# A change to a kernel

A Trainium2 kernel in raw Bass. Each change is traced through the code before it is run; then its result is given, and at the end why.

## The inputs

From the reference program:

~~~python
kernel_name = 'mk_sandwich_d2_jaxref_r8_255d4e'
~~~

The reference program's inputs, by name, type and shape:

~~~text
L0_attn_hidden_states: float32 [2, 1024, 256]
L0_attn_slope_rate: float32 [16, 1, 1]
L0_attn_w_qkv: float32 [6144, 256]
L0_attn_w_gate: float32 [2048, 256]
L0_attn_w_out: float32 [256, 2048]
L0_attn_norm_w: float32 [2048]
L0_ffn_gate_w: float32 [16, 256]
L0_ffn_w_gate_up: float32 [16, 256, 352]
L0_ffn_w_down: float32 [16, 176, 256]
L0_ffn_shared_gate_up: float32 [256, 704]
L0_ffn_shared_down: float32 [352, 256]
L1_attn_Wq: float32 [256, 256]
L1_attn_bq: float32 [256]
L1_attn_Wk: float32 [256, 32]
L1_attn_bk: float32 [32]
L1_attn_Wv: float32 [256, 32]
L1_attn_bv: float32 [32]
L1_attn_Wo: float32 [256, 256]
L1_attn_bo: float32 [256]
L1_ffn_w_gate_up: float32 [2048, 256]
L1_ffn_w_down: float32 [256, 1024]
~~~

## The kernel

This version passes the check below. Parts that the changes do not touch are left out, as marked.

~~~python
import math
import numpy as np
import concourse.bass as bass
from concourse import mybir
from concourse.alu_op_type import AluOpType as ALU
from contextlib import ExitStack
F32 = mybir.dt.float32
F32R = mybir.dt.float32r
BF16, F16 = mybir.dt.bfloat16, mybir.dt.float16
I32 = mybir.dt.int32
ACT = mybir.ActivationFunctionType
AX = mybir.AxisListType
P = 128
BATCH, SEQ, HID = 2, 1024, 256
TOK = BATCH * SEQ
TT = TOK // P
KT = HID // P
SEG = 512
# ... lines 19 to 26 left out
def three_passes(nc, out, lhs, rhs, first=True, last=True, skip=False):
# ... lines 28 to 34 left out
class Scope:
    def __init__(self, nc, name):
        self.nc, self.name, self.stack, self.sems = nc, name, ExitStack(), []
        self.row, self.row_names, self.row_used = None, (), 0
# ... lines 39 to 53 left out
    def sb(self, name, shape, dt=F32):
        if name in self.row_names:
            first, self.row_used = self.row_used, self.row_used + math.prod(shape[1:])
            part = self.row[:, first:self.row_used]
            if len(shape) == 4:
                part = part.rearrange("p (a b c) -> p a b c", a=shape[1], b=shape[2])
            return part
        return self.stack.enter_context(self.nc.sbuf_tensor(f"{self.name}_{name}", shape, dt))
    def banks(self, n, first=0):
        return [self.stack.enter_context(self.nc.psum_tensor(f"{self.name}_bank{i}", [P, SEG], F32)) for i in range(n)]
    def sem(self, name):
        self.sems.append(self.stack.enter_context(self.nc.semaphore(f"{self.name}_{name}")))
        return self.sems[-1]
class Chain:
    def __init__(self, eng, sem, base=0):
        self.eng, self.sem, self.base, self.n = eng, sem, base, 0
# ... lines 70 to 77 left out
class Decays:
    def __init__(self, c, keep):
        self.keep = keep
        self.slopes, self.neg, self.cols = c.sb("slopes", [P, NH]), c.sb("neg", [P, NH]), c.sb("cols", [P, 1])
        self.ages, self.rows = c.sb("ages", [P, P]), c.sb("rows", [P, P])
        self.mask, self.query = c.sb("decay_mask", [P, NH, P]), c.sb("query_decay", [P, NH, P])
        self.key, self.chunk = c.sb("key_decay", [P, NH]), c.sb("chunk_decay", [P, NH])
        self.slopes_in, self.numbered, self.ready, self.exps, self.masked = (c.sem(n) for n in ("slopes_in", "numbered", "ready", "exps", "masked"))
# ... lines 86 to 118 left out
class Norms:
    ROUNDS = SEGS + 2
    def __init__(self, c, keep, tag, y, banks, z_all=None, pool_from=SEGS + 1):
        self.pool_from, self.added, self.z_y_ready = pool_from, c.sem(f"{tag}_added"), c.sem(f"{tag}_z_y")
        self.keep, self.y, self.banks, self.z_all, self.odd_banks = keep, y, banks, z_all, None
        sb = lambda n, shape, dt=F32: c.sb(f"{tag}_{n}", shape, dt)
        self.stats, self.mean_var = sb("stats", [P, 2 * TPS, 6]), sb("mean_var", [P, 2 * TPS, 2])
        self.spread, self.root, self.scale, self.shift = (sb(n, [P, 2 * TPS]) for n in ("spread", "root", "scale", "shift"))
        self.z_one = sb("z_x", [P, TPS, HID]) if z_all is None else None
        self.spread_ready, self.root_ready, self.affine_ready, self.z_x_ready, self.turned, self.high, self.low = (
            c.sem(f"{tag}_{n}") for n in ("spread", "root", "affine", "z_x", "turned", "high", "low"))
        self.first = 0 if y is not None else 1
        self.z_x_dve = c.sem(f"{tag}_z_x_dve")
        if y is not None:
            self.power, self.powered = sb("power", [P, TPS]), c.sem(f"{tag}_powered")
            kinds = "yx"
            self.late_stats, self.late_mean_var = ({k: sb(f"{n}_{k}", [P, TPS, w]) for k in kinds} for n, w in (("late_stats", 6), ("late_mean_var", 2)))
            self.late_spread, self.late_square = ({k: sb(f"{n}_{k}", [P, TPS]) for k in kinds} for n in ("late_spread", "late_square"))
            self.late_scale, self.late_shift = ({k: sb(f"{n}_{k}", [P, SEGS, TPS]) for k in kinds} for n in ("late_scale", "late_shift"))
            self.late_known, self.late_root, self.late_affine = ({k: c.sem(f"{tag}_{n}_{k}") for k in kinds} for n in ("known", "late_root", "late_affine"))
# ... lines 139 to 146 left out
    def dve_round(self, dve, chain, r, y_wait=None, split=True):
# ... lines 148 to 187 left out
    def dve_late_stats(self, dve, chain, k, n, y_wait=None):
# ... lines 189 to 206 left out
    def dve_late_affine(self, dve, chain, k, n, by_act=False):
# ... lines 208 to 264 left out
    def dve_low(self, dve, g):
        for k in range(KT):
            dve.wait_ge(self.high, KT * g + k + 1)
            at = slice(g * SEG, (g + 1) * SEG)
            dve.tensor_tensor(self.keep.xT_lo[:, k, at], self.pair(g)[k][:], self.keep.xT_hi[:, k, at].bitcast(F32),
                              ALU.subtract).then_inc(self.low, 1)
# ... lines 271 to 281 left out
    def act_high(self, act, g):
        for k in range(KT):
            act.wait_ge(self.turned, KT * g + k + 1)
            act.activation(self.keep.xT_hi[:, k, g * SEG:(g + 1) * SEG], self.pair(g)[k][:], ACT.Copy).then_inc(self.high, 1)
# ... lines 286 to 293 left out
    def pe_turn(self, pe, g):
        pe.wait_ge(self.z_x_ready, g + 1)
        for k in range(KT):
            before = 1 if self.odd_banks is None else 2
# ... lines 298 to 304 left out
class AttentionOutput:
    def __init__(self, c, keep, y):
        self.keep, self.y = keep, y
        keep.more = c.sb("more", [P, 2048])
        keep.expert_down = c.row[0:IH, :].rearrange("p (e n f) -> p e n f", e=NE, n=2)
        self.ones = c.sb("ones", [P, 2])
        self.spread, self.root, self.factor = (c.sb(n, [P, TT]) for n in ("spread", "root", "factor"))
        self.ones_ready, self.sums, self.spread_ready, self.root_ready, self.factor_ready, self.back, self.y_ready = (
            c.sem(n) for n in ("ones", "sums", "spread", "root", "factor", "back", "y_ready"))
# ... lines 314 to 352 left out
        for half in range(2):
# ... lines 354 to 360 left out
        for half in range(2):
# ... lines 362 to 366 left out
def linear_attention(nc, keep, x, slope, w_pairs, wout_pairs, norm_w, output, after):
    with Scope(nc, "lin") as c:
        raw = c.sb("raw", [P, KT, 1024])
        w_hi, w_lo = c.sb("w_hi", [P, KT, 1024], F32R), c.sb("w_lo", [P, KT, 1024], F32R)
# ... lines 371 to 380 left out
        bank = c.banks(8)
        sem = c.sem
        raw_in, raw_out_in, norm_sem = sem("raw_in"), sem("raw_out_in"), sem("norm_in")
        w_hi_done, w_lo_done, wo_done, wo_hi_done = sem("w_hi"), sem("w_lo"), sem("wo"), sem("wo_hi")
        q_mm, k_mm, v_mm, g_mm, t_mm, s_mm, d_mm, o_mm, w_mm = (sem(n + "_mm") for n in "qkvgtsdow")
# ... lines 386 to 400 left out
        def pe_pass(pe, hp, first, last_pass=False):
# ... lines 402 to 526 left out
        HALVES = (slice(0, 512), slice(512, 1024))
# ... lines 528 to 623 left out
        def dve_split_half(dve, hp, n):
            dve.wait_ge(w_hi_done, 2 * hp + 1 + n)
            half = HALVES[n]
# ... lines 627 to 635 left out
        def dve_pass(dve, hp, first, last, chain, norms_chain=None):
# ... lines 637 to 703 left out
        def pool_pass(pool, hp, first, last=False):
# ... lines 705 to 802 left out
    keep.x = c.sb("x", [P, TT, HID])
    keep.xT_hi = c.sb("xT_hi", [P, KT, TOK], F32R)
    keep.xT_lo = c.sb("xT_lo", [P, KT, TOK], F32R)
    keep.ident = c.sb("ident", [P, P])
# ... lines 807 to 814 left out
class Affine:
    def __init__(self, c, tag, used):
        sb = lambda n, shape, dt=F32: c.sb(f"{tag}_{n}", shape, dt)
        self.stats, self.mean_var = sb("stats", [P, TPS, 6]), sb("mean_var", [P, TPS, 2])
        self.var, self.scale, self.shift, self.t = (sb(n, [P, TPS]) for n in ("var", "scale", "shift", "t"))
        self.stats_ready, self.ready, self.spread_ready, self.root_ready = (c.sem(f"{tag}_{n}") for n in ("stats", "affine", "spread", "root"))
        self.used, self.power, self.powered = used, sb("power", [P, TPS]), c.sem(f"{tag}_powered")
    def statistics(self, dve, chain, tiles, g, half):
        js = (2 * half, 2 * half + 1)
        for j in js:
            chain.step(dve.bn_stats(self.stats[:, j, :], tiles[:, j, :]))
        chain.wait()
        for j in js:
            if g and j == 0:
                dve.wait_ge(self.ready, g)
            dve.bn_aggr(self.mean_var[:, j, :], self.stats[:, j, :]).then_inc(self.stats_ready, 1)
# ... lines 831 to 839 left out
    def scale_and_shift(self, eng, chain, g):
        eng.wait_ge(self.stats_ready, TPS * (g + 1))
        chain.step(eng.tensor_scalar(self.t[:], self.mean_var[:, :, 0], -1.0, None, ALU.mult))
        chain.link(eng.tensor_scalar(self.var[:], self.mean_var[:, :, 1], LN_EPS, None, ALU.add))
        if g:
            eng.wait_ge(self.used, g)
        eng.wait_ge(self.powered, 1)
        chain.link(eng.tensor_tensor(self.scale[:], self.var[:], self.power[:], ALU.pow))
        eng.tensor_tensor(self.shift[:], self.t[:], self.scale[:], ALU.mult).then_inc(self.ready, 1)
class AddNorm:
    def __init__(self, c, keep, tag, y, z=None, added=None):
        self.x, self.y = keep.x, y
        self.z = c.sb(f"{tag}_z", [P, TPS, HID])[:] if z is None else z
        self.z_ready, self.added = c.sem(f"{tag}_z"), added or c.sem(f"{tag}_added")
        self.affine = Affine(c, tag, self.z_ready)
    def statistics(self, dve, chain, g, half):
        self.affine.statistics(dve, chain, self.y[:, g * TPS:(g + 1) * TPS, :], g, half)
# ... lines 857 to 921 left out
class TurnNorm:
    def __init__(self, c, keep, tag, z):
        self.keep, self.banks, self.z = keep, None, z
        self.z_ready, self.turned, self.high, self.low = (c.sem(f"{tag}_{n}") for n in ("z", "turned", "high", "low"))
        self.affine = Affine(c, tag, self.z_ready)
    def statistics(self, dve, chain, g, half):
        self.affine.statistics(dve, chain, self.keep.x[:, g * TPS:(g + 1) * TPS, :], g, half)
    def act_apply(self, act, g):
        act.wait_ge(self.affine.ready, g + 1)
        if g:
            act.wait_ge(self.turned, KT * g)
        apply(act, self.z, self.keep.x[:, g * TPS:(g + 1) * TPS, :], self.affine).then_inc(self.z_ready, 1)
    def pe_turn(self, pe, g):
        pe.wait_ge(self.z_ready, g + 1)
        for k in range(KT):
            if g:
                pe.wait_ge(self.low, KT * (g - 1) + k + 1)
            for j in range(TPS):
                last = pe.transpose(self.banks[k][:, j * P:(j + 1) * P], self.z[:, j, k * P:(k + 1) * P], self.keep.ident[:])
            last.then_inc(self.turned, 1)
    def act_high(self, act, g):
        for k in range(KT):
            act.wait_ge(self.turned, KT * g + k + 1)
            act.activation(self.keep.xT_hi[:, k, g * SEG:(g + 1) * SEG], self.banks[k][:], ACT.Copy).then_inc(self.high, 1)
    def dve_low(self, dve, g):
        for k in range(KT):
            dve.wait_ge(self.high, KT * g + k + 1)
            at = slice(g * SEG, (g + 1) * SEG)
            dve.tensor_tensor(self.keep.xT_lo[:, k, at], self.banks[k][:], self.keep.xT_hi[:, k, at].bitcast(F32),
                              ALU.subtract).then_inc(self.low, 1)
class Fetched:
    def __init__(self, c, widths, up, down):
        self.widths = widths
        self.raw = up.rearrange("p (k n) -> p k n", k=KT)
        self.raw_d = down.rearrange("p (j f) -> p j f", f=HID)
        self.up_in, self.down_in = c.sem("up_in"), c.sem("down_in")
    def load(self, sp, w_up, w_down):
        for f in range(KT):
            sp.dma_start(self.raw[:, f, :], w_up[f * P:(f + 1) * P, :]).then_inc(self.up_in, DMA)
        for j, w in enumerate(self.widths):
# ... lines 962 to 969 stand in the diff
        if self.whole_down:
            self.loaded = c.sb("loaded", [P, n_up + J * HID + LOADED_PAD])
# ... lines 972 to 983 stand in the diff
        self.starts = [sum(widths[:j]) for j in range(self.J)]
        J, W = self.J, self.W
        self.weights = w = weights or SwigluWeights(c, widths)
        self.split_before = False
        self.parts = {g: (g * TPS, TPS) for g in range(SEGS)}
# ... lines 989 to 996 stand in the diff
            c.sem(n) for n in ("g_mm", "u_mm", "down_mm", "silu", "product", "rounded", "h", "y"))
# ... lines 998 to 1018 stand in the diff
        for i, cols in enumerate(self.columns(j)):
            pool.wait_ge(self.up_hi, 2 * j + i + 1)
            pool.tensor_tensor(self.w_lo[:, :, cols], self.raw[:, :, cols], self.w_hi[:, :, cols].bitcast(F32), ALU.subtract).then_inc(self.up_lo, 1)
    def pe_up_first(self, pe, norms):
        w, (toks, wide) = self.widths[0], self.tokens(0)
        parts = list(enumerate(zip(self.columns(0), (self.bank[0], self.bank[2]), (self.g_mm, self.u_mm))))
        pe.wait_ge(norms.high, KT)
        for i, (cols, to, _) in parts:
            pe.wait_ge(self.up_hi, i + 1)
            for f in range(KT):
                pe.matmul(to[0:w, wide], self.w_hi[:, f, cols], self.keep.xT_hi[:, f, toks], start=f == 0, stop=False)
        for i, (cols, to, _) in parts:
            pe.wait_ge(self.up_lo, i + 1)
            for f in range(KT):
                pe.matmul(to[0:w, wide], self.w_lo[:, f, cols], self.keep.xT_hi[:, f, toks], start=False, stop=False)
        for i, (cols, to, sem) in parts:
            for f in range(KT):
                pe.wait_ge(norms.low, f + 1)
# ... lines 1037 to 1039 left out
        first, count = self.parts[g]
        return slice(first * P, (first + count) * P), slice(0, count * P)
    def act_step(self, act, g, j):
        n, w = (g - self.start) * self.J + j, self.widths[j]
        b = n % 2
        _, wide = self.tokens(g)
        act.wait_ge(self.g_mm, n + 1)
        if n >= 2:
            act.wait_ge(self.product_sb, n - 1)
        act.activation(self.silu[0:w, b, wide], self.bank[b][0:w, wide], ACT.Silu).then_inc(self.silu_sb, 1)
    def act_output(self, act, g):
        act.wait_ge(self.down_mm, (g - self.start + 1) * self.J)
        first, count = self.parts[g]
# ... lines 1053 to 1057 left out
        _, wide = self.tokens(g)
# ... lines 1059 to 1071 left out
        _, wide = self.tokens(g)
# ... lines 1073 to 1077 left out
    def pe_up(self, pe, g, j):
# ... lines 1079 to 1083 left out
        if g == self.start and not self.split_before:
            for i, (cols, to, sem) in enumerate(zip(self.columns(j), (self.bank[b], self.bank[2 + b]), (self.g_mm, self.u_mm))):
                pe.wait_ge(self.up_hi, 2 * j + i + 1)
                for f in range(KT):
                    w_hi = self.w_hi[:, f, cols]
# ... lines 1089 to 1095 left out
        for cols, to, sem in zip(self.columns(j), (self.bank[b], self.bank[2 + b]), (self.g_mm, self.u_mm)):
# ... lines 1097 to 1100 left out
    def pe_down(self, pe, g, j):
# ... lines 1102 to 1111 left out
        first, count = self.parts[g]
        h_hi, h_lo, d_hi, d_lo = self.h_hi[0:w, b], self.h_lo[0:w, b], self.d_hi[0:w, j, :], self.d_lo[0:w, j, :]
# ... lines 1114 to 1124 left out
    def pe_down_whole(self, pe, g, j):
        n, w = (g - self.start) * self.J + j, self.widths[j]
        first, count = self.parts[g]
        if n == 0 and not self.split_before:
            pe.wait_ge(self.down_in, self.J * DMA)
        pe.wait_ge(self.product_sb, n + 1)
        for t in range(count):
            to = self.bank[4 + (first + t) % TPS // 2][:, t % 2 * HID:(t % 2 + 1) * HID]
            last = pe.matmul(to, self.h[0:w, n % 2, t * P:(t + 1) * P], self.raw_d[0:w, j, :],
                             start=j == 0 and t % 2 == 0, stop=j == self.J - 1, skip_group_check=True)
# ... lines 1135 to 1144 stand in the diff
        after = AddNorm(c, keep, "after", y, None, keep.last_added)
        own, pool_own, stored = keep.ffn_own, c.sem("pool_own"), keep.stored
        J = net.J
        last_tiles = [bank[5][:, i * HID:(i + 1) * HID] for i in range(2)]
        begun = c.sb("begun", [P, 1])
        with nc.Block() as block:
            @block.sync
            def _(sp):
                sp.wait_ge(keep.ffn_ready, 1)
                for g in range(SEGS):
                    sp.wait_ge(after.added, g + 1)
# ... lines 1156 to 1158 left out
                sp.wait_ge(after.added, SEGS + 1)
# ... lines 1160 to 1162 left out
            def _(pool):
                chain = Chain(pool, pool_own)
                pool.memset(begun[:], 0.0).then_inc(keep.ffn_ready, 1)
                pool.memset(after.affine.power[:], -0.5).then_inc(after.affine.powered, 1)
                before.affine.scale_and_shift(pool, chain, 1)
                before.add(pool, 1)
                for g in range(SEGS):
# ... lines 1170 to 1174 left out
                    if g + 2 < SEGS:
                        before.affine.scale_and_shift(pool, chain, g + 2)
                        before.add(pool, g + 2)
                after.pool_scale_first(pool)
            @block.vector
# ... lines 1180 to 1195 stand in the diff
                        if 2 <= j < 4 and g:
                            dve.wait_ge(net.y_sb, 2 * g)
                            after.statistics(dve, chain, g - 1, j - 2)
                        if j == 4 + late and g + 1 < SEGS:
                            turn.dve_low(dve, g + 1)
# ... lines 1201 to 1210 left out
                dve.wait_ge(net.down_mm, (SEGS + 1) * J)
                after.dve_statistics_last(dve, chain, last_tiles)
                after.dve_spread_half(dve, LAST, 1)
                after.dve_finish_last(dve, chain, LAST, last_tiles)
# ... lines 1215 to 1228 stand in the diff
                            if j == 2 + late:
                                turn.act_apply(act, g + 1)
                            if j == 3 + late:
                                turn.act_high(act, g + 1)
                        if j == (4 if g < LAST else J - 1) and g:
# ... lines 1234 to 1242 left out
                act.wait_ge(after.affine.powered, 1)
                act.activation(after.affine.t[:, 0:2], after.affine.power[:, 0:2], ACT.Sqrt, scale=-1.0)
                after.act_root_second(act)
                act.wait_ge(after.added, SEGS + 2)
                act.dma_start(out[:, TT - 1, :], keep.x[:, TT - 1, :]).then_inc(stored, DMA)
            @block.tensor
            def _(pe):
                pe.wait_ge(keep.ffn_ready, 1)
# ... lines 1251 to 1257 stand in the diff
                        if j == (3 + LATE if g == 0 else 3) and g + 1 < SEGS:
                            turn.pe_turn(pe, g + 1)
                for j in range(J):
                    net.pe_up(pe, SEGS, j)
                    n = SEGS * J + j - 2
# ... lines 1263 to 1273 left out
class Router:
    def __init__(self, nc, c, keep, banks, place, dead):
        self.nc, self.keep = nc, keep
# ... lines 1277 to 1295 left out
        self.before, self.every = c.sb("before", [P, P], BF16), c.sb("every", [P, P], BF16)
# ... lines 1297 to 1311 left out
        self.gate_in, self.gate_hi, self.gate_lo, self.made, self.logits_high_mm, self.logits_mm = (
            c.sem(n) for n in ("gate_in", "gate_hi", "gate_lo", "made", "logits_high_mm", "logits_mm"))
        self.score_in, self.shifted, self.exps, self.chosen_ready, self.ranks = (
            c.sem(n) for n in ("score_in", "shifted", "exps", "chosen_ready", "ranks"))
# ... lines 1316 to 1319 left out
    def pool_constants(self, pool):
        made, upto, before = self.made, self.upto, self.before
# ... lines 1322 to 1425 left out
        chosen, every, bank = self.chosen, self.every, self.ranks_bank
# ... lines 1427 to 1468 left out
class Experts:
# ... lines 1470 to 1472 left out
    def __init__(self, c, keep, net, banks, tokens_x, sorted_y, tiles_ready, copies):
        self.keep, self.bank, self.tokens_x, self.sorted_y = keep, banks, tokens_x, sorted_y
# ... lines 1475 to 1480 left out
        self.silu = tiles(flat(net.silu), 2 * KT * P, 2, INNER)
# ... lines 1482 to 1511 left out
        N, X, keep, bank = self.N, self.X, self.keep, self.bank
# ... lines 1513 to 1578 left out
        N, bank, keep = self.N, self.bank, self.keep
# ... lines 1580 to 1607 left out
        N, X, bank, keep = self.N, self.X, self.bank, self.keep
# ... lines 1609 to 1641 left out
    keep.route = y, output, norms, w_up, w_down, gate_w, expert_up
def experts(nc, keep, expert_down, tokens_x, sorted_y):
    y, output, norms, w_up, w_down, gate_w, expert_up = keep.route
    with Scope(nc, "route") as c:
        bank = c.banks(8)
        normed = norms.z_all
        keep.spare = c.sb("spare", [P, TPS, HID])[:]
        norms.banks, norms.odd_banks = bank[6:8], bank[2:4]
        net = Swiglu(nc, c, keep, y, bank, SHARED, weights=keep.shared)
# ... lines 1651 to 1655 left out
        J = net.J
# ... lines 1657 to 1789 left out
    keep.ffn_own = c.sem("ffn_own")
    keep.weight1, keep.weight2 = c.sb("weight1", [P, TT]), c.sb("weight2", [P, TT])
    keep.slots = c.sb("slots", [P, 2, TT], I32)
    keep.slot1, keep.slot2 = (keep.slots[:, b, :] for b in range(2))
    keep.expert_of = c.sb("expert_of", [PARTS, SLOT_TILES], I32)
    keep.slot_token = c.sb("slot_token", [P, SLOT_TILES], I32)
    keep.arrived = [c.sem(f"arrived{t}") for t in range(TT)]
    keep.xs_in = [c.sem(f"xs_in{b}") for b in range(4)]
    keep.k_moved = [c.sem(f"k_moved{b}") for b in range(BATCH)]
    keep.ffn_ready = c.sem("ffn_ready")
    keep.stored, keep.last_added = c.sem("stored"), c.sem("last_added")
    keep.k_zero, keep.v_zero, keep.v_one = c.sem("k_zero"), c.sem("v_zero"), c.sem("v_one")
# ... lines 1802 to 1805 left out
WH, WD, WG, WIN = 16, 16, 2, 32
REP = WH // WG
STEP = WIN // 2
USED = SEQ // WIN * STEP + STEP
WPAIRS = SEQ // WIN // 2
GD = WG * WD
RR = REP // 4
class WindowWeights:
    def __init__(self, c):
        sb = c.sb
        self.wq, self.wq_hi, self.wq_lo = sb("wq", [P, KT, HID]), sb("wq_hi", [P, KT, HID], F32R), sb("wq_lo", [P, KT, HID], F32R)
        self.wkv, self.wkv_hi, self.wkv_lo = sb("wkv", [P, KT, P]), sb("wkv_hi", [P, KT, P], F32R), sb("wkv_lo", [P, KT, P], F32R)
        self.wo, self.bo = sb("wo", [P, RR, HID]), sb("bo", [P, HID])
        self.bq, self.bkv = sb("bq", [P, RR]), sb("bkv", [2 * GD, 1])
        self.zero, self.arrived, self.split_hi, self.split_lo = (c.sem(n) for n in ("wkv_zero", "win_arrived", "win_split_hi", "win_split_lo"))
# ... lines 1821 to 1828 left out
        for to, source in loads:
# ... lines 1830 to 1832 left out
    def act_high(self, act):
        act.wait_ge(self.arrived, self.loads * DMA)
        act.activation(self.wkv_hi[:], self.wkv[:], ACT.Copy).then_inc(self.split_hi, 1)
        act.activation(self.wq_hi[:], self.wq[:], ACT.Copy).then_inc(self.split_hi, 1)
    def dve_low(self, dve):
        for n, (whole, hi, lo) in enumerate(((self.wkv, self.wkv_hi, self.wkv_lo), (self.wq, self.wq_hi, self.wq_lo))):
            dve.wait_ge(self.split_hi, n + 1)
            dve.tensor_tensor(lo[:], whole[:], hi[:].bitcast(F32), ALU.subtract).then_inc(self.split_lo, 1)
# ... lines 1841 to 1843 left out
class GroupNorm:
    def __init__(self, c, tag, keep, y, tiles, z, turned, power, by_tile=False, by_dve=()):
        self.keep, self.y, self.tiles, self.n, self.power = keep, y, tiles, len(tiles), power
        self.by_tile, self.by_dve = by_tile, by_dve
        sb = lambda n, shape: c.sb(f"{tag}_{n}", shape)
        kinds = "yx" if turned else "y"
# ... lines 1850 to 1858 stand in the diff
    def part(self, k, i):
        return self.z[k][i // TPS][:, i % TPS, :]
# ... lines 1861 to 1886 left out
    def add(self, eng):
        eng.wait_ge(self.z_ready["y"], self.n)
        for first in range(0, self.n, TPS):
            count = min(TPS, self.n - first)
            xs = self.keep.x[:, self.tiles[first]:self.tiles[first] + count, :]
            eng.tensor_tensor(xs, xs, self.z["y"][first // TPS][:, 0:count, :], ALU.add).then_inc(self.added, 1)
# ... lines 1893 to 1934 left out
        first = self.tiles[0] * P
        return slice(first, first + SEG), slice(first + SEG, first + SEG + TAIL_ROWS)
    def pe_turn(self, pe, banks):
        for j in range(TPS):
            self.pe_wait_x(pe, j)
            for k in range(KT):
                last = pe.transpose(banks[k][:, j * P:(j + 1) * P], self.part("x", j)[:, k * P:(k + 1) * P], self.keep.ident[:])
                if j == TPS - 1:
                    last.then_inc(self.turned, 1)
    def pe_turn_tail(self, pe, bank):
# ... lines 1945 to 1948 left out
        last.then_inc(self.turned, 1)
    def act_high(self, act, banks):
        at, _ = self.columns()
        for k in range(KT):
            act.wait_ge(self.turned, k + 1)
            act.activation(self.keep.xT_hi[:, k, at], banks[k][:], ACT.Copy).then_inc(self.high, 1)
    def tail(self, bank):
        return bank[:, 0:KT * TAIL_ROWS].rearrange("p (k i) -> p k i", k=KT)
    def act_high_tail(self, act, bank):
        act.wait_ge(self.turned, KT + 1)
        act.activation(self.keep.xT_hi[:, :, self.columns()[1]], self.tail(bank), ACT.Copy).then_inc(self.high, 1)
    def dve_low(self, dve, banks):
        at, _ = self.columns()
        for k in range(KT):
            dve.wait_ge(self.high, k + 1)
            dve.tensor_tensor(self.keep.xT_lo[:, k, at], banks[k][:], self.keep.xT_hi[:, k, at].bitcast(F32), ALU.subtract).then_inc(self.low, 1)
    def dve_low_tail(self, dve, bank):
        at = self.columns()[1]
        dve.wait_ge(self.high, KT + 1)
# ... lines 1968 to 1982 stand in the diff
        turned = bank[6:8]
        turn.banks = turned
        RING, AHEAD = 8, 3
        got = keep.acc[:].rearrange("p s k t -> p (s k t)").rearrange("p (b r f) -> p b r f", b=2, r=RING)
        z = {"y": [spare, before.z[:, 0:1, :]], "x": [turn.z, before.z[:, 1:2, :]]}
# ... lines 1988 to 1990 left out
        rest = [GroupNorm(c, f"rest{b}", keep, y, list(range(b * PER_BATCH + USED_TILES, (b + 1) * PER_BATCH)), z, False, power) for b in range(BATCH)]
        ORDER = [t for group in used + rest for t in group.tiles]
        STEPS = [(g, j) for g in range(SHARED_EARLY, SEGS) for j in range(net.J)]
        arrived = keep.arrived
        wq_hi, wq_lo, wkv_hi, wkv_lo = weights.wq_hi, weights.wq_lo, weights.wkv_hi, weights.wkv_lo
# ... lines 1996 to 2002 stand in the diff
        vdup = oP[:, 1].rearrange("p r n -> p (r n)").rearrange("p (m h g k) -> p m h g k", m=WPAIRS, h=2, g=WG)
        less, prob = ([a[:, x, :] for x in range(2)] for a in (net.silu, net.h))
        pT, raw_o = [sb(f"pT{x}", [P, SEG])[:] for x in range(2)], [sb(f"raw_o{x}", [P, 4, VS])[:] for x in range(2)]
        most, inv = ([sb(f"{n}{x}", [P, SEG // WIN]) for x in range(2)] for n in ("most", "inv"))
# ... lines 2007 to 2009 left out
        q3_sb = [c.sem(f"q3_{n}") for n in range(BATCH * RR)]
        q_mm, kv_mm, v_mm, q_sb, kv_sb, v_sb = (c.sem(n) for n in ("q_mm", "kv_mm", "v_mm", "q_sb", "kv_sb", "v_sb"))
        s_mm, most_sb, less_sb, prob_sb, t_mm, pT_sb, o_mm, raw_o_sb, inv_sb, o_sb, y_mm, y_sb = (
            c.sem(n) for n in ("s_mm", "most", "less", "prob", "t_mm", "pT", "o_mm", "raw_o", "inv", "o", "y_mm", "y_done"))
        k_moved, q_moved = keep.k_moved, [c.sem(f"q_moved{n}") for n in range(BATCH * RR)]
        HALF = USED // 2
        JOBS = [(b, rr, mq) for b in range(BATCH) for mq in range(4) for rr in range(RR)]
        NJ, NB = len(JOBS), len(JOBS) // BATCH
# ... lines 2018 to 2027 left out
        def move_q(eng, b, rr, rs):
            eng.wait_ge(q_sb, 2 * (b * RR + rr) + 2)
            for r in rs:
                for half in range(2):
                    eng.dma_start(q2[rows(b, half), rr * 4 + r, :],
                                  qT[r * GD:(r + 1) * GD, b, rr, half * STEP:half * STEP + WPAIRS * WIN]).then_inc(q_moved[b * RR + rr], DMA)
# ... lines 2034 to 2040 left out
        with nc.Block() as block:
# ... lines 2042 to 2061 left out
            def _(pool):
                chain = Chain(pool, pool_own)
                weights.pool_zero(pool)
                for norm in (before, turn):
                    pool.memset(norm.affine.power[:], -0.5).then_inc(norm.affine.powered, 1)
# ... lines 2067 to 2086 left out
                for n in range(NJ):
# ... lines 2088 to 2095 left out
                    if n == 4:
                        c0.add(pool)
# ... lines 2098 to 2109 stand in the diff
                chain = Chain(dve, own)
                (a, b), (c0, c1) = used, rest
# ... lines 2112 to 2122 left out
                def arrange(n, part):
                    dve.wait_ge(q_moved[n], 8 * DMA)
                    to, source = arranged(n, part)
                    dve.tensor_copy(to, source).then_inc(q3_sb[n], 1)
# ... lines 2127 to 2142 left out
                for i in range(2 * WG):
                    dve.memset(v2[i * WIN:(i + 1) * WIN, :, :, 2 * GD + i:2 * GD + i + 1], 1.0).then_inc(v_one, 1)
# ... lines 2145 to 2148 left out
                for i in range(NJ + 7):
                    if i < NJ:
                        x = i % 2
                        scores = by_window(bank[x][:])
                        dve.wait_ge(s_mm, i + 1)
                        dve.tensor_reduce(most[x][:], scores, AX.X, ALU.max).then_inc(most_sb, 1)
                        dve.wait_ge(most_sb, i + 1)
# ... lines 2156 to 2164 stand in the diff
                    if i == 0:
                        arrange(0, 1)
                    if i == 2:
                        b.dve_low(dve, turned)
# ... lines 2169 to 2183 left out
                    if 5 <= i < NJ + 5:
# ... lines 2185 to 2187 left out
                        if bb and mq == 0 and rr == 0:
                            dve.wait_ge(v_mm, BATCH)
                        dve.transpose(oP[:, bb, rr, mq * 4 * 2 * WIN:(mq + 1) * 4 * 2 * WIN], o[n % 2]).then_inc(oP_sb, 1)
# ... lines 2191 to 2193 left out
                    if 7 <= i and JOBS[i - 7][1] == RR - 1:
# ... lines 2195 to 2198 left out
                        dve.tensor_tensor(y[:, 2 * t:2 * t + 2, :], bank[5][:].rearrange("p (a f) -> p a f", a=2),
                                          bo[:].rearrange("p (o f) -> p o f", o=1).broadcast_to([P, 2, HID]), ALU.add).then_inc(y_sb, 1)
# ... lines 2201 to 2208 stand in the diff
                def take_kv(b):
                    for n in range(2):
# ... lines 2211 to 2232 left out
                def arrange(n, part):
                    act.wait_ge(q_moved[n], 8 * DMA)
                    to, source = arranged(n, part)
                    act.activation(to, source, ACT.Copy).then_inc(q3_sb[n], 1)
# ... lines 2237 to 2241 left out
                act.activation(k2, zero[:, 0:1].rearrange("p (h g n) -> p h g n", h=1, g=1).broadcast_to([P, 2, WG, WPAIRS * WIN]), ACT.Copy).then_inc(k_zero, 1)
# ... lines 2243 to 2262 left out
                for i in range(NJ + 4):
# ... lines 2264 to 2277 left out
                    if i < NJ:
                        act.wait_ge(less_sb, i + 1)
# ... lines 2280 to 2284 left out
                    if 2 <= i < NJ + 2:
# ... lines 2286 to 2289 left out
                        act.activation(pT[n % 2], bank[2 + n % 2][:], ACT.Copy).then_inc(pT_sb, 1)
# ... lines 2291 to 2299 left out
                    if i == 10:
                        act.wait_ge(c0.added, c0.adds())
                        c1.act_apply(act, "y", range(c1.n))
# ... lines 2303 to 2315 stand in the diff
                    toks = slice(b * SEQ + n * HALF, b * SEQ + (n + 1) * HALF)
                    for f in range(KT):
                        last = three_passes(nc, to[:, 0:HALF], (w_hi[:, f, cols], w_lo[:, f, cols]),
                                            (keep.xT_hi[:, f, toks], keep.xT_lo[:, f, toks]), f == 0, f == KT - 1)
                    return last
                def project_kv(b):
                    pe.wait_ge(used[b].high if b == 0 else used[b].low, KT + 1)
                    pe.wait_ge(weights.split_lo, 2)
                    for n in range(2):
# ... lines 2325 to 2329 left out
                        if b == n == 0:
                            pe.wait_ge(used[b].low, KT + 1)
# ... lines 2332 to 2342 left out
                def turn_v(b):
                    pe.wait_ge(vdup_sb, b + 1)
                    if b:
                        pe.wait_ge(q_sb, 2 * BATCH * RR)
# ... lines 2347 to 2364 left out
                for i in range(NJ + 7):
                    if i < NJ:
# ... lines 2367 to 2379 left out
                        last.then_inc(s_mm, 1)
                    if 2 <= i < NJ + 2:
                        n = i - 2
                        pe.wait_ge(prob_sb, n + 1)
                        if n == 0:
                            pe.wait_ge(q_sb, 2 * RR)
                        if n >= 2:
                            pe.wait_ge(pT_sb, n - 1)
# ... lines 2388 to 2390 left out
                    if 3 <= i < NJ + 3:
                        n = i - 3
                        b, rr, mq = JOBS[n]
                        pe.wait_ge(pT_sb, n + 1)
# ... lines 2395 to 2401 left out
                    if i == 1:
                        pe.wait_ge(used[0].low, KT + 1)
# ... lines 2404 to 2407 left out
                        project_kv(1)
                    if i in (4, 5):
# ... lines 2410 to 2416 stand in the diff
                        b, t = JOBS[n][0], pair(n)
                        pe.wait_ge(oP_sb, n + 1)
                        if t == 0:
                            pe.wait_ge(used[1].low, KT + 1)
                        else:
                            pe.wait_ge(y_sb, t)
                        for a in range(2):
                            tile = JOBS[n][2] * 2 + a
                            for rr in range(RR):
# ... lines 2426 to 2431 stand in the diff
def build_program(nc, a, out, tokens_x, sorted_y):
    keep = Keep()
    with Scope(nc, "keep") as whole:
# ... lines 2435 to 2437 left out
        with Scope(nc, "linear_out") as c:
# ... lines 2439 to 2443 left out
            with Scope(nc, "window") as c_window:
                window = WindowWeights(c_window)
                with Scope(nc, "shared") as c_shared:
                    keep.shared = SwigluWeights(c_shared, SHARED)
                    with Scope(nc, "experts_up") as c_up:
                        keep.expert_up, keep.expert_up_in = c_up.sb("expert_up", [P, NE, KT, 2 * INNER]), c_up.sem("expert_up_in")
                        close_attention_and_route(nc, keep, y, output, after, a["shared_gate_up"], a["shared_down"], a["gw"], tokens_x, a["wgu"])
                        experts(nc, keep, a["wdn"], tokens_x, sorted_y)
# ... lines 2452 to 2459 stand in the diff
           L1_ffn_w_gate_up, L1_ffn_w_down):
# ... lines 2461 to 2474 left out
    tokens_x = nc.dram_tensor("tokens_x", (TOK, HID), F32).ap()
    sorted_y = nc.dram_tensor("sorted_y", (SLOTS, HID), F32).ap()
    build_program(nc, a, out, tokens_x, sorted_y)
    return run_bass_kernel_spmd(nc, [arrays], core_ids=[0]).results[0]["out"]
~~~

## The check

Each version is built for the chip and then run in the instruction-level simulator with its race detector on. The run must end, and the outputs must be finite and agree with the reference within bounds. A version can fail by a data race, a semaphore race, a deadlock, NaN or inf, wrong values, a read of memory that it has not written, or a refusal by the build. The simulator fills memory that was never written with NaN and refuses most reads of bytes that still belong to an earlier tile.

## Change 1, to the kernel above

~~~diff
--- before.py
+++ after.py
@@ -962,8 +962,16 @@
             start = sum(self.widths[:j])
             sp.dma_start(self.raw_d[0:w, j, :], w_down[start:start + w, :]).then_inc(self.down_in, DMA)
 LOADED_PAD = 16
+class Signals:
+    NAMES = ("up_hi", "up_lo", "g_mm", "u_mm")
+    def __init__(self, c):
+        self.made = {n: c.sem(f"ffn_{n}") for n in self.NAMES}
+class Room:
+    def __init__(self, scope, signals, others=True):
+        self.sb = scope.sb
+        self.sem = lambda name: signals.made[name] if name in signals.NAMES else scope.sem(name) if others else None
 class SwigluWeights:
-    def __init__(self, c, widths, fetched=None):
+    def __init__(self, c, widths, fetched=None, first=None):
         J, W = len(widths), sum(widths)
         n_up = KT * 2 * W
         self.whole_down = fetched is None
@@ -972,12 +980,14 @@
             self.d = c.sb("d", [P, J, HID])
             fetched = Fetched(c, widths, self.loaded[:, 0:n_up], self.d[:].rearrange("p j f -> p (j f)"))
         self.raw, self.raw_d, self.up_in, self.down_in, self.load = fetched.raw, fetched.raw_d, fetched.up_in, fetched.down_in, fetched.load
-        self.w_lo, self.w_hi = c.sb("w_lo", [P, KT, 2 * W], F32R), c.sb("w_hi", [P, KT, 2 * W], F32R)
-        if not self.whole_down:
+        self.w_lo, self.w_hi = first or (c.sb("w_lo", [P, KT, 2 * W], F32R), c.sb("w_hi", [P, KT, 2 * W], F32R))
+        if first:
+            self.d_lo = self.d_hi = None
+        elif not self.whole_down:
             self.d_lo, self.d_hi = c.sb("d_lo", [P, J, HID], F32R), c.sb("d_hi", [P, J, HID], F32R)
         self.up_hi, self.down_hi, self.up_lo, self.down_lo = (c.sem(n) for n in ("up_hi", "down_hi", "up_lo", "down_lo"))
 class Swiglu:
-    def __init__(self, nc, c, keep, y, banks, widths, start=0, weights=None):
+    def __init__(self, nc, c, keep, y, banks, widths, start=0, weights=None, only_up=False):
         self.start = start
         self.nc, self.keep, self.y, self.bank, self.widths = nc, keep, y, banks, widths
         self.J, self.W = len(widths), sum(widths)
@@ -989,8 +999,9 @@
         self.whole_down = w.whole_down
         self.raw, self.raw_d, self.w_lo, self.w_hi = w.raw, w.raw_d, w.w_lo, w.w_hi
         self.up_in, self.down_in, self.up_hi, self.down_hi, self.up_lo, self.down_lo = w.up_in, w.down_in, w.up_hi, w.down_hi, w.up_lo, w.down_lo
-        self.silu, self.h = c.sb("silu", [P, 2, SEG]), c.sb("h", [P, 2, SEG])
-        if not self.whole_down:
+        if not only_up:
+            self.silu, self.h = c.sb("silu", [P, 2, SEG]), c.sb("h", [P, 2, SEG])
+        if not self.whole_down and not only_up:
             self.d_lo, self.d_hi = w.d_lo, w.d_hi
             self.h_hi, self.h_lo = c.sb("h_hi", [P, 2, SEG], F32R), c.sb("h_lo", [P, 2, SEG], F32R)
         self.g_mm, self.u_mm, self.down_mm, self.silu_sb, self.product_sb, self.rounded, self.h_sb, self.y_sb = (
@@ -998,21 +1009,27 @@
     def columns(self, j):
         return [slice(b + self.starts[j], b + self.starts[j] + self.widths[j]) for b in (0, self.W)]
     def act_high(self, act, j):
-        w = self.widths[j]
+        self.act_high_up(act, j)
+        if not self.whole_down:
+            self.act_high_down(act, j)
+    def act_high_up(self, act, j):
         act.wait_ge(self.up_in, KT * DMA)
         for cols in self.columns(j):
             act.activation(self.w_hi[:, :, cols], self.raw[:, :, cols], ACT.Copy).then_inc(self.up_hi, 1)
-        if self.whole_down:
-            return
+    def act_high_down(self, act, j):
+        w = self.widths[j]
         act.wait_ge(self.down_in, self.J * DMA)
         act.activation(self.d_hi[0:w, j, :], self.raw_d[0:w, j, :], ACT.Copy).then_inc(self.down_hi, 1)
     def dve_low(self, dve, j):
-        w = self.widths[j]
+        self.dve_low_up(dve, j)
+        if not self.whole_down:
+            self.dve_low_down(dve, j)
+    def dve_low_up(self, dve, j):
         for i, cols in enumerate(self.columns(j)):
             dve.wait_ge(self.up_hi, 2 * j + i + 1)
             dve.tensor_tensor(self.w_lo[:, :, cols], self.raw[:, :, cols], self.w_hi[:, :, cols].bitcast(F32), ALU.subtract).then_inc(self.up_lo, 1)
-        if self.whole_down:
-            return
+    def dve_low_down(self, dve, j):
+        w = self.widths[j]
         dve.wait_ge(self.down_hi, j + 1)
         dve.tensor_tensor(self.d_lo[0:w, j, :], self.raw_d[0:w, j, :], self.d_hi[0:w, j, :].bitcast(F32), ALU.subtract).then_inc(self.down_lo, 1)
     def pool_low(self, pool, j):
@@ -1135,10 +1152,11 @@
         last.then_inc(self.down_mm, 1)
 FFN = [P] * 8
 LATE = 2
-def feed_forward(nc, keep, y, before, turn, fetched, out):
+def feed_forward(nc, keep, y, before, turn, fetched, signals, out):
     with Scope(nc, "ffn") as c:
         bank = c.banks(8)
-        net = Swiglu(nc, c, keep, y, bank, FFN, weights=SwigluWeights(c, FFN, fetched))
+        room = Room(c, signals)
+        net = Swiglu(nc, room, keep, y, bank, FFN, weights=SwigluWeights(room, FFN, fetched))
         turn.banks = bank[6:8]
         LAST = SEGS - 1
         net.parts[LAST], net.parts[LAST + 1] = (LAST * TPS, 2), (LAST * TPS + 2, 2)
@@ -1180,16 +1198,15 @@
             def _(dve):
                 chain = Chain(dve, own)
                 dve.wait_ge(keep.ffn_ready, 1)
-                net.dve_low(dve, 0)
-                for half in range(2):
-                    before.statistics(dve, chain, 1, half)
-                net.dve_low(dve, 1)
+                net.dve_low_down(dve, 0)
                 for g in range(SEGS):
                     late = LATE if g == 0 else 0
                     for j in range(J):
-                        if g == 0 and j + 2 < J:
-                            net.dve_low(dve, j + 2)
                         net.dve_step(dve, chain, g, j)
+                        if g == 0 and j < 2:
+                            net.dve_low_down(dve, j + 1)
+                        if g == 0 and j + 3 < J:
+                            net.dve_low(dve, j + 3)
                         if 0 <= j - late < 2 and g + 1 < SEGS:
                             dve.wait_ge(before.added, g + 2)
                             turn.statistics(dve, chain, g + 1, j - late)
@@ -1215,14 +1232,15 @@
             @block.scalar
             def _(act):
                 act.wait_ge(keep.ffn_ready, 1)
-                net.act_high(act, 0)
-                net.act_high(act, 1)
+                net.act_high_down(act, 0)
                 for g in range(SEGS):
                     late = LATE if g == 0 else 0
                     for j in range(J):
-                        if g == 0 and j + 2 < J:
-                            net.act_high(act, j + 2)
                         net.act_step(act, g, j)
+                        if g == 0 and j < 2:
+                            net.act_high_down(act, j + 1)
+                        if g == 0 and j + 3 < J:
+                            net.act_high(act, j + 3)
                         if g == j == 0:
                             before.act_apply(act, 1)
                         if g + 1 < SEGS:
@@ -1251,7 +1269,8 @@
                 for g in range(SEGS):
                     pe.wait_ge(turn.low, KT * (g + 1))
                     for j in range(J):
-                        net.pe_up(pe, g, j)
+                        if g or j >= 2:
+                            net.pe_up(pe, g, j)
                         if j >= 2 or g:
                             n = g * J + j - 2
                             net.pe_down(pe, n // J, n % J)
@@ -1850,9 +1869,10 @@
         self.stats, self.mean_var = ({k: sb(f"{n}_{k}", [P, self.n, w]) for k in kinds} for n, w in (("stats", 6), ("mean_var", 2)))
         self.minus, self.spread, self.scale, self.shift = ({k: sb(f"{n}_{k}", [P, self.n]) for k in kinds} for n in ("minus", "spread", "scale", "shift"))
         self.known, self.affine_ready, self.z_ready = ({k: c.sem(f"{tag}_{n}_{k}") for k in kinds} for n in ("known", "affine", "z"))
-        self.added, self.turned, self.high, self.low = (c.sem(f"{tag}_{n}") for n in ("added", "turned", "high", "low"))
+        self.added = c.sem(f"{tag}_added")
         self.z_dve = c.sem(f"{tag}_z_dve") if by_dve else None
-        self.shifted = c.sem(f"{tag}_shifted")
+        if turned:
+            self.turned, self.high, self.low, self.shifted = (c.sem(f"{tag}_{n}") for n in ("turned", "high", "low", "shifted"))
         self.z = z
     def source(self, k):
         return self.y if k == "y" else self.keep.x
@@ -1968,15 +1988,19 @@
         dve.tensor_tensor(self.keep.xT_lo[:, :, at], self.tail(bank), self.keep.xT_hi[:, :, at].bitcast(F32), ALU.subtract).then_inc(self.low, 1)
 def combine_and_norm(nc, keep, sorted_y, y, window, w):
     keep.sorted_y = sorted_y
-def window_attention(nc, keep, y, weights, before, turn, fetched, w):
+def window_attention(nc, keep, y, weights, before, turn, fetched, signals, w):
     with Scope(nc, "tail") as c:
         sb = c.sb
         sorted_y = keep.sorted_y
-        q3 = sb("q3", [P, RR, WPAIRS, 4, WIN])
+        with ExitStack() as sooner:
+            q3 = sooner.enter_context(nc.sbuf_tensor("tail_q3", [P, RR, WPAIRS, 4, WIN], F32))
+            q2 = sooner.enter_context(nc.sbuf_tensor("tail_q2", [P, REP, WPAIRS * WIN], F32))
+        up_lo, up_hi = (sb(n, [P, KT, 2 * sum(FFN)], F32R) for n in ("up_lo", "up_hi"))
         sb("rest_of_split", [P, 256])
         bank = c.banks(8)
         net = Swiglu(nc, c, keep, y, bank, SHARED, SHARED_EARLY, keep.shared)
         net.split_before = True
+        ffn = Swiglu(nc, Room(c, signals, False), keep, y, bank, FFN, 0, SwigluWeights(Room(c, signals, False), FFN, fetched, (up_lo, up_hi)), True)
         oP = sb("oP", [P, BATCH, RR, WPAIRS * 2 * WIN])
         spare = sb("spare", [P, TPS, HID])[:]
         own, pool_own, taken = c.sem("own"), c.sem("pool_own"), c.sem("taken")
@@ -1996,7 +2020,6 @@
         wo, bo, bq, bkv = weights.wo, weights.bo, weights.bq, weights.bkv
         qT = sb("qT", [P, BATCH, RR, USED])
         kvT = keep.squares[0:2 * GD, 0:BATCH * USED].rearrange("p (b t) -> p b t", b=BATCH)
-        q2 = sb("q2", [P, REP, WPAIRS * WIN])
         k2 = keep.more.rearrange("p (h g n) -> p h g n", h=2, g=WG)
         VS = 2 * GD + 2 * WG
         v2 = sb("v2", [P, BATCH, WPAIRS, VS])
@@ -2098,12 +2121,12 @@
                     if n == 5:
                         a.pool_shift_x(pool)
                     if n == 6:
+                        before.affine.scale_and_shift(pool, chain, 0)
+                    if n == 7:
                         b.pool_shift_x(pool)
                     if n == 8:
                         c1.add(pool)
-                    if n == 7:
-                        before.affine.scale_and_shift(pool, chain, 0)
-                    if n == 11:
+                    if n == 10:
                         turn.affine.scale_and_shift(pool, chain, 0)
             @block.vector
             def _(dve):
@@ -2156,9 +2179,10 @@
                         if i >= 2:
                             dve.wait_ge(prob_sb, i - 1)
                         dve.tensor_tensor(by_window(less[x]), scores, spread_w(most[x][:]), ALU.subtract).then_inc(less_sb, 1)
-                    if i == NJ - 1:
+                    if i == NJ - 3:
                         dve.wait_ge(a.shifted, a.n)
                         before.add(dve, 0)
+                    if i == NJ - 2:
                         dve.wait_ge(before.added, 1)
                         for half in range(2):
                             turn.statistics(dve, chain, 0, half)
@@ -2201,8 +2225,18 @@
                         if t < 2:
                             dve.wait_ge(y_sb, t + 1)
                             before.statistics(dve, chain, 0, t)
-                    if i == NJ + 5:
+                    if i == NJ - 1:
+                        dve.wait_ge(s_mm, NJ)
+                        ffn.dve_low_up(dve, 0)
+                    if i == NJ + 1:
+                        ffn.dve_low_up(dve, 1)
+                    if i == NJ + 3:
                         turn.dve_low(dve, 0)
+                    if i == NJ + 4:
+                        for half in range(2):
+                            before.statistics(dve, chain, 1, half)
+                    if i == NJ + 6:
+                        ffn.dve_low_up(dve, 2)
             @block.scalar
             def _(act):
                 (a, b), (c0, c1) = used, rest
@@ -2303,13 +2337,20 @@
                     if i == NB - 1:
                         arrange(RR + 1, 0)
                         arrange(RR + 1, 1)
-                    if i == NB + 5:
+                    if i == NB + 3:
                         before.act_apply(act, 0)
+                    if i == NB + 4:
+                        for n in range(BATCH * RR):
+                            act.wait_ge(q3_sb[n], 2)
+                        ffn.act_high_up(act, 0)
+                    if i in (NB + 5, NB + 6):
+                        ffn.act_high_up(act, i - NB - 4)
                     if i == NJ - 1:
                         act.activation(table[:], power[:, 0:1], ACT.Silu)
-                    if i == NJ + 1:
+                    if i == NJ:
                         turn.act_apply(act, 0)
-                turn.act_high(act, 0)
+                    if i == NJ + 2:
+                        turn.act_high(act, 0)
             @block.tensor
             def _(pe):
                 def project(to, w_hi, w_lo, cols, b, n):
@@ -2410,7 +2451,7 @@
                         project_q(1, i - 4)
                     if i == 6:
                         turn_v(1)
-                    if i == NJ + 5:
+                    if i == NJ + 2:
                         turn.pe_turn(pe, 0)
                     if 6 <= i < NJ + 6 and JOBS[i - 6][1] == RR - 1:
                         n = i - 6
@@ -2426,6 +2467,13 @@
                                 last = pe.matmul(bank[5][:, a * HID:(a + 1) * HID], oP[:, b, rr, tile * P:(tile + 1) * P], wo[:, rr, :],
                                                  start=rr == 0, stop=rr == RR - 1)
                         last.then_inc(y_mm, 1)
+                    if i == NJ + 3:
+                        pe.wait_ge(less_sb, NJ)
+                        pe.wait_ge(pT_sb, NJ)
+                        pe.wait_ge(turn.low, KT)
+                        ffn.pe_up(pe, 0, 0)
+                    if i == NJ + 5:
+                        ffn.pe_up(pe, 0, 1)
 def lay_out_window(Wq, bq, Wk, bk, Wv, bv, Wo, bo):
     return {"Wq": Wq, "bq": np.ascontiguousarray(bq.reshape(RR, P).T), "Wk": Wk, "bk": bk.reshape(GD, 1),
             "Wv": Wv, "bv": bv.reshape(GD, 1), "Wo": Wo, "bo": bo}
@@ -2452,8 +2500,9 @@
                     combine_and_norm(nc, keep, sorted_y, y, window, a)
                 before, turn = AddNorm(c_window, keep, "before", y), TurnNorm(c_window, keep, "turn", c_window.sb("turn_z", [P, TPS, HID])[:])
                 fetched = Fetched(c_window, FFN, keep.acc[:].rearrange("p s k t -> p (s k t)"), keep.squares[:])
-                window_attention(nc, keep, y, window, before, turn, fetched, a)
-                feed_forward(nc, keep, y, before, turn, fetched, out.rearrange("b (t p) f -> p (b t) f", p=P))
+                signals = Signals(c_window)
+                window_attention(nc, keep, y, window, before, turn, fetched, signals, a)
+                feed_forward(nc, keep, y, before, turn, fetched, signals, out.rearrange("b (t p) f -> p (b t) f", p=P))
 def kernel(L0_attn_hidden_states, L0_attn_slope_rate, L0_attn_w_qkv, L0_attn_w_gate, L0_attn_w_out, L0_attn_norm_w,
            L0_ffn_gate_w, L0_ffn_w_gate_up, L0_ffn_w_down, L0_ffn_shared_gate_up, L0_ffn_shared_down,
            L1_attn_Wq, L1_attn_bq, L1_attn_Wk, L1_attn_bk, L1_attn_Wv, L1_attn_bv, L1_attn_Wo, L1_attn_bo,
~~~

### Trace

1. The diff, hunk by hunk.
 - `Signals` and `Room`: four semaphores (`up_hi`, `up_lo`, `g_mm`, `u_mm`) made in `c_window`, shared by two scopes.
 - `SwigluWeights(first=)` and `Swiglu(only_up=)`: borrow `w_lo`/`w_hi`, skip the other tiles.
 - `act_high`/`dve_low`: split into up and down halves.
 - `feed_forward`: up-splits 0..2, the statistics of group 1 and `pe_up(0, 0..1)` removed; the down-splits reordered.
 - `GroupNorm`: the turned semaphores and `shifted` exist only if `turned`.
 - `window_attention`: `q3`, `q2` released at once, then `up_lo`, `up_hi` allocated; pool, DVE, ACT and PE steps move earlier; the ffn up-split and two `pe_up` calls are added.
 - Callers pass `signals`.

2. Space. `q3` is 2*16*4*32 = 4096 floats, 16384 bytes; `q2` is 8*512 = 4096 floats, 16384 bytes. `up_lo` and `up_hi` are 2*2048 floats each, 16384 bytes. With the released space reused, `up_lo` lies on `q3` and `up_hi` on `q2`, and the tail does not grow.

3. Does `up_hi` overwrite `q2` too early? ACT writes it at i = NB+4 = 12 after `act.wait_ge(q3_sb[n], 2)` for all four n. Each n has two `arrange` parts, each incrementing `q3_sb[n]` after its copy. Those copies wait on `q_moved[n]`, so the DMA writes are behind them too. The last ACT `arrange` is at i = 7. Closed by that wait.

4. Does `up_lo` overwrite `q3` while scores are being formed? `dve.wait_ge(s_mm, NJ)` precedes `ffn.dve_low_up(dve, 0)` at i = 15. `s_mm` rises on each job's last matmul, and the Trainium skill's TensorE page says matmuls start and complete in program order. At 16 every `q3` read is over.

5. Who writes the ffn's `w_hi` columns for j = 0..2? They are written as `tail_up_hi` and read as `ffn_w_hi`. In the ffn scope the first SBUF allocations are `w_lo` and `w_hi`, since `fetched` skips `loaded` and `d`; the tail's first surviving ones are `up_lo`, `up_hi`, with equal sizes, order and dtype. Addresses therefore agree if allocation is a stack. Nothing allocated between writes there; `bank` is PSUM. The PSUM banks are all eight in both scopes, so `bank[0..3]` coincide. The bytes hold written values; whether a different name over them is refused is not shown.

6. `Room(c, signals, False)` returns None for `down_hi`, `silu` and the rest. Does `only_up` touch a None? The tail calls `act_high_up`, `dve_low_up` and `pe_up(0, 0)`, `pe_up(0, 1)`. The printed parts use only the four shared semaphores and `up_in`, which comes from `fetched`; n = 0 and 1 leave the n >= 2 reuse waits idle as `act_step` does. Lines 1079 to 1083 are left out.

7. Semaphore values across scopes. The tail makes `up_hi` 6, `up_lo` 6, `g_mm` 2, `u_mm` 2. In ffn, `pe_up(0, 2)` waits `up_hi` 5 and 6; `act_high(3)` raises it to 8, and `dve_low_up(3)` waits 7 and 8. `act_step(0, 0)` waits `g_mm` 1. The counts continue without a gap.

8. Down-splits. ACT issues d0, d1, d3, d2, d4, and so on; DVE lows follow the same order. Can `pe_down(0, 2)` pass on `down_lo` 3 when that third increment is d3? DVE `dve_low_down(3)` waits `down_hi` 4, which needs d2 on ACT after `act_step(0, 1)`. That step depends on `g_mm` 2 only, so there is no cycle. PE reaches `pe_down(0, 2)` after `pe_up(0, 4)`, whose first-group split needs `up_lo` for j = 4. DVE issues those after `dve_low_down(2)`, and the skill's PSUM page calls the VectorE queue strict FIFO. The same holds through the `dve_step(0, 2)` product. The threshold is misleading, but the read of d2 is ordered.

9. Pool reordering. `before.affine.scale_and_shift` at n = 6 needs `stats_ready` 4. DVE gives the second half at i = 10 (t = 1), where it transposes job 5. If pool makes `o` per job, job 5 precedes n = 6, so pool stops only after what DVE i = 10 needs. Turn's scaling at n = 10 needs DVE i = 14, which transposes job 9; both moved by one. ACT i = 11 `before.act_apply` needs that n = 6, and DVE i = 13 needs ACT i = 11. No cycle shows. The pool's own waits, lines 2088 to 2095, are left out.

10. `b.pool_shift_x` now follows the scaling. Could `before.act_apply` overwrite `before.z` under it? `a` and `b` share `z`, and `a` shifts at n = 5, after `b` was turned at i = 1; a shift reading `z["x"]` would already have found the wrong group. So it works elsewhere, and DVE still waits `a.shifted` before `before.add(dve, 0)`.

11. The early turn. ACT i = 16 applies, PE i = 18 transposes into `bank[6:8]`, ACT i = 18 copies, DVE i = 19 subtracts. ACT's loop ends at i = 19, so `act_high` at NJ+2 runs. The earlier readers of `xT_hi` on PE precede `turned`. Scores use banks 0 and 1, transposes 2 and 3, y bank 5; the `o` bank is left out.

12. `ffn.pe_up(0, 0)` at PE i = 19 writes `bank[0]`, `bank[2]`. Waits: `less_sb` 16 (DVE's last score read), `pT_sb` 16 (ACT's last read of banks 2 and 3), `turn.low` 2. Its `up_lo` 2 comes from DVE i = 15. The y matmul of that trip is issued first, so DVE i = 20, needing `y_mm` 7, is served. `pe_up(0, 1)` at i = 21 uses banks 1 and 3, with `up_lo` 4 from DVE i = 17. No engine waits on a later one.

13. Statistics of group 1 at DVE i = 20 read y tiles 4..7, written at t = 2, 3 (i = 12, 14). Is that same-engine read guarded? DVE has waited `y_mm` 7 in that trip, and PE waited `y_sb` 6 before it, which covers t = 3. `mean_var` is guarded by `dve.wait_ge(self.ready, g)`. Pool's later `stats_ready` 8 is met.

14. The `rest` groups lose `turned`, `high`, `low`, `shifted`. The printed uses, such as `c0.add`, `c1.act_apply("y")` and `added`, read none of those names.

15. Weighing. The riskiest access is `up_hi` written on `q2`'s bytes and later read as `ffn_w_hi`; the `q3_sb` waits and equal allocation order close it. The remaining doubt is a refusal of the changed name, or a pool wait in unseen lines. The forecast is a pass.

Verdict before the run: it passes the check (chance of passing: 70 in 100).

### Result

The version read memory that it had not written, or went out of bounds.

~~~text
RuntimeError: Attempt to read data for psum tensor ffn_bank0 (id: 25) accessed memory that's potentially conflicting with
  - tail_bank0 (line 63, 
~~~

## Trying a fix

The message, cut after `(line 63, `, says `ffn_bank0` was read where the bytes count as `tail_bank0`'s. Change 1 makes `ffn.pe_up(pe, 0, 0)` write `bank[0]` and `bank[2]` in the tail, then drops the ffn's first two `pe_up` calls. `act_step(0, 0)` passes on `g_mm` 1 and reads `self.bank[0]`, a new tensor from the ffn's own `c.banks(8)`. Equal addresses do not make it the tensor that was written. Banks 1 to 3 have the same slip, and so have `up_lo` and `up_hi`, later read as the ffn's `w_lo` and `w_hi`. A repair has to carry the tensors themselves across both scopes. `Signals(c_window)` outlives both and is made just before them. Making the pair there, right after `q3` and `q2` are released, keeps their places in SBUF.

~~~diff
--- before.py
+++ after.py
@@ -967,7 +967,12 @@
     def __init__(self, c):
         self.made = {n: c.sem(f"ffn_{n}") for n in self.NAMES}
+        with ExitStack() as sooner:
+            self.q3 = sooner.enter_context(c.nc.sbuf_tensor("tail_q3", [P, RR, WPAIRS, 4, WIN], F32))
+            self.q2 = sooner.enter_context(c.nc.sbuf_tensor("tail_q2", [P, REP, WPAIRS * WIN], F32))
+        self.up = tuple(c.sb(n, [P, KT, 2 * sum(FFN)], F32R) for n in ("up_lo", "up_hi"))
+        self.bank = c.banks(8)
 class Room:
     def __init__(self, scope, signals, others=True):
-        self.sb = scope.sb
+        self.sb, self.others = scope.sb, others
         self.sem = lambda name: signals.made[name] if name in signals.NAMES else scope.sem(name) if others else None
 class SwigluWeights:
@@ -982,5 +987,5 @@
         self.raw, self.raw_d, self.up_in, self.down_in, self.load = fetched.raw, fetched.raw_d, fetched.up_in, fetched.down_in, fetched.load
         self.w_lo, self.w_hi = first or (c.sb("w_lo", [P, KT, 2 * W], F32R), c.sb("w_hi", [P, KT, 2 * W], F32R))
-        if first:
+        if first and not c.others:
             self.d_lo = self.d_hi = None
         elif not self.whole_down:
@@ -1155,7 +1160,7 @@
 def feed_forward(nc, keep, y, before, turn, fetched, signals, out):
     with Scope(nc, "ffn") as c:
-        bank = c.banks(8)
+        bank = signals.bank
         room = Room(c, signals)
-        net = Swiglu(nc, room, keep, y, bank, FFN, weights=SwigluWeights(room, FFN, fetched))
+        net = Swiglu(nc, room, keep, y, bank, FFN, weights=SwigluWeights(room, FFN, fetched, signals.up))
         turn.banks = bank[6:8]
         LAST = SEGS - 1
@@ -1993,13 +1998,9 @@
         sb = c.sb
         sorted_y = keep.sorted_y
-        with ExitStack() as sooner:
-            q3 = sooner.enter_context(nc.sbuf_tensor("tail_q3", [P, RR, WPAIRS, 4, WIN], F32))
-            q2 = sooner.enter_context(nc.sbuf_tensor("tail_q2", [P, REP, WPAIRS * WIN], F32))
-        up_lo, up_hi = (sb(n, [P, KT, 2 * sum(FFN)], F32R) for n in ("up_lo", "up_hi"))
+        q3, q2, bank = signals.q3, signals.q2, signals.bank
         sb("rest_of_split", [P, 256])
-        bank = c.banks(8)
         net = Swiglu(nc, c, keep, y, bank, SHARED, SHARED_EARLY, keep.shared)
         net.split_before = True
-        ffn = Swiglu(nc, Room(c, signals, False), keep, y, bank, FFN, 0, SwigluWeights(Room(c, signals, False), FFN, fetched, (up_lo, up_hi)), True)
+        ffn = Swiglu(nc, Room(c, signals, False), keep, y, bank, FFN, 0, SwigluWeights(Room(c, signals, False), FFN, fetched, signals.up), True)
         oP = sb("oP", [P, BATCH, RR, WPAIRS * 2 * WIN])
         spare = sb("spare", [P, TPS, HID])[:]
~~~

Both scopes now write and read the same eight bank tensors and the same split pair, so neither handover changes its tensor. The two pairs still take 32768 bytes per partition at the same place, and `d_lo`, `d_hi` are still allocated next in the ffn, so the space total should stay. The semaphore counts do not change. What remains is a race or wrong value later in the ffn, which the first run never reached, such as the reordered down-splits. A pass is more likely than not. Chance of passing: 77 in 100.

The patched version passed the check.

The run confirms that one owner for the banks and the split pair removes the refusal, and that nothing behind it fails; the patched version was not run on a chip. If allocation is a stack, instructions and addresses stay as they were, so likely only the check is quieted. No order or overlap is given up. No run tested the `self.up` hunk apart from `self.bank`, so its need is not proven.

## Why change 1 failed

The deciding rule stands in the check: most reads of bytes that still belong to an earlier tile are refused, as this one was. Before the change, the ffn's own `pe_up` wrote its banks and its own splits wrote `w_hi` and `w_lo` before anything in that scope read them, so each read found its own tensor.

A chip has no tile names. Both scopes take all eight banks that the Trainium skill's PSUM page gives a partition, so with the same order of allocation the bytes would be right and only the checker objects; that order is likely, and was not run.

The trace in hindsight. Step 5 went wrong. It reached the very place, noting that the two scopes' banks coincide and that the ffn reads weights the tail wrote, and then said "whether a different name over them is refused is not shown". The check states that refusal, so equal addresses could not close the question. `Scope.banks` builds the name from `self.name`, which shows two tensors before any run.

Step 15 repeated the error: it closed the riskiest access with "equal allocation order" and left the refusal of the name as a remaining doubt.

Step 5 also named the same slip in SBUF, `tail_up_hi` read as `ffn_w_hi`. The run stopped on the bank, so that one was not run by itself; in the patched version both nets take `signals.up`. The counts in steps 2, 4, 7 and 8 hold.

To carry over. When a change lets one scope write bytes that a later scope reads, check that both use the same tensor object, in PSUM as in SBUF: under a checker that tracks owners, a second allocation at the same address is another tile, and most reads through it before it is written under its own name are refused.
